# A change to a kernel

A Trainium2 kernel in raw Bass. Each change is traced through the code before it is run; then its result is given, and at the end why.

## The inputs

From the reference program:

~~~python
kernel_name = 'mk_gnn_resnorm_d4_gnn_r8_f2c5f4'
~~~

The reference program's inputs, by name, type and shape:

~~~text
x: float32 [12500, 64]
src: int32 [200000]
dst: int32 [200000]
edge_attr_64: float32 [200000, 64]
edge_type_8: int32 [200000]
edge_weight: float32 [200000]
L0_gnn_W_self: float32 [64, 64]
L0_gnn_W_neigh: float32 [64, 64]
L0_gnn_bias: float32 [64]
L1_gnn_W1: float32 [64, 64]
L1_gnn_b1: float32 [64]
L1_gnn_W2: float32 [64, 64]
L1_gnn_b2: float32 [64]
L2_gnn_W: float32 [64, 128]
L2_gnn_b: float32 [64]
L2_gnn_gamma: float32 [64]
L2_gnn_beta: float32 [64]
L3_gnn_W_self: float32 [64, 64]
L3_gnn_b_self: float32 [64]
L3_gnn_W: float32 [8, 64, 64]
L3_gnn_att_src: float32 [8, 64]
L3_gnn_att_dst: float32 [8, 64]
L3_gnn_bias: float32 [8, 64]
~~~

## The kernel

This version passes the check below. Parts that the changes do not touch are left out, as marked.

~~~python
import concourse.bass as bass
from concourse import mybir
from contextlib import ExitStack
N, E, D, R = 12500, 200000, 64, 8
P, S = 128, 8
GE = P * S
G = -(-E // GE)
EP = G * GE
Q = 4
IT = G // Q
W = 128
NW = -(-N // W)
NP = NW * W
FW = 32
BT = 7
NB = NW // BT
BC = BT * W
# ... lines 18 to 20 left out
HROW = 72
T = EP // P
SG = G // 2
CH = 14
NCH = G // CH
CR = CH * R
H = 64
L = GE + 2 * H
LB = L + 8
LAG = 2 * CH + 4
BODY = 2 * CH
# ... lines 32 to 42 left out
def program(nc, x, src_p, dst_p, type_p, weight_p, dst_f, type_f, dst_c, dst_w, type_w, edge_attr, weights, out):
# ... lines 44 to 46 left out
    x1_d, x2_d, x3_d = dram("x1_d", (NP, D)), dram("x2_d", (NP, D)), dram("x3_d", (NP, D))
    rel_d = dram("rel_d", (NP * R, HROW))
    he_d = dram("he_d", (G, P, S * HROW))
# ... lines 50 to 52 left out
    with ExitStack() as ctx:
        sb = lambda n, s, d=f32: ctx.enter_context(nc.sbuf_tensor(n, s, d))
        ps = lambda n, s: ctx.enter_context(nc.psum_tensor(n, s, f32))
        sem = lambda n: ctx.enter_context(nc.semaphore(n))
        ident, iota = sb("ident", [128, 128]), sb("iota", [128, W])
        fine_col, node_col = sb("fine_col", [128, NP // FW]), sb("node_col", [128, NW])
        half_col = sb("half_col", [128, 2 * NW])
        rel_col = sb("rel_col", [128, R])
# ... lines 61 to 64 left out
        sdw, brow = sb("sdw", [2 * D, 2 * R]), sb("brow", [1, HROW])
        ident_b = sb("ident_b", [HROW + 1, HROW])
        eps_col, root_table = sb("eps_col", [128, 1]), sb("root_table", [128, NS_ROOTS])
        idx = sb("idx", [P, Q, S], i32)
        gat = sb("gat", [P, Q, S, HROW])
        ea = sb("ea", [P, Q, S, D])
        msg = sb("msg", [P, 2, S, HROW])
        oh = sb("oh", [P, 2, S, W])
        dstf, edge_w, typef = [sb(n, [P, G + 1, S]) for n in ("dstf", "edge_w", "typef")]
        trip, trip_s = sb("trip", [128, T * 3]), sb("trip_s", [128, T * 3])
        drow, oht = sb("drow", [128, 2, GE], i16), sb("oht", [128, S * W], bf16)
        toh, sel, sel2 = sb("toh", [P, 2, S, R]), sb("sel", [P, S, 2, 3 * R]), sb("sel2", [P, S, 2])
        own_rel, own_group = sb("own_rel", [CR, 1]), sb("own_group", [CR, CH])
        rec = sb("rec", [P, S * CH])
        sum_t = sb("sum_t", [128, NP + W - FW])
# ... lines 80 to 87 left out
        xs, xt = sb("xs", [128, 2, BT, D]), sb("xt", [128, 2, BC])
        work = sb("work", [128, 4 * LB])
        def part_of(buf, at, *shape):
# ... lines 91 to 93 left out
            flat, names = buf[:, at:at + size], "abc"[:len(shape)]
# ... lines 95 to 101 left out
        tight = lambda buf, n: buf[:, :, :, :].rearrange("p q s c -> p (q s c)")[:, 0:n * S * D]\
            .rearrange("p (q s d) -> p q s d", q=n, s=S)
        got, msg_d = tight(gat, Q), tight(msg, 2)
        pair_of = lambda buf, k, s: buf[:, k, s:s + 2, :].rearrange("p s d -> p (s d)")
# ... lines 106 to 113 left out
        self_h = [part_of(buf, 0, BT, R, D) for buf in (trip, trip_s)]
        self_y = [part_of(buf, BT * R * D, BT, D) for buf in (trip, trip_s)]
        hst = sum_t[:, 0:2 * BT * R * HROW].rearrange("p (u t r c) -> p u t r c", u=2, t=BT, r=R)
# ... lines 117 to 120 left out
        hre = ea[:, :, :, :].rearrange("p q s d -> p (q s d)")[:, 0:2 * S * HROW]
        hre = hre.rearrange("p (u s c) -> p u s c", u=2, s=S)
        spread_of = lambda buf, at, n: buf[0:P, at:at + n * (CH + 2) * R].rearrange("p (s g r) -> p s g r", s=n, r=R)
        wide_most = spread_of(xs[:, :, :, :].rearrange("p u t d -> p (u t d)"), 0, S - 1)
        wide_last = spread_of(trip, 4328, 1)
        wide = [wide_most[:, s, :, :] for s in range(S - 1)] + [wide_last[:, 0, :, :]]
# ... lines 127 to 132 stand in the diff
        any_mask, any_val = [sum_t[:, k * HE:(k + R) * HE].rearrange("p (r e) -> p r e", r=R) for k in (8, 16)]
        any_dst = drow[:, 0, 0:HE]
        any_max, any_self = dtab[:, :, 0:R], dtab[:, :, R:2 * R]
        any_den = part_of(trip_s, 0, NW, R)
        any_col = trip_s[:, NW * R:(NW + 1) * R].unsqueeze(1)
        any_row = ea[0:1, 0, :, :].rearrange("a s d -> a (s d)")[:, 0:HE]
        p_all = ps("p_all", [128, 4, 512])
        p_sum, p_tr = p_all[:, 0:2, :], p_all[:, 2:4, :]
        p_a, p_b = ps("p_a", [128, 2, 512]), ps("p_b", [128, 2, 512])
        p_tr_flat = p_tr[:, :, :].rearrange("p a c -> p (a c)")
        cont = p_all[0:CR, 1:4, :].rearrange("p a c -> p (a c)")[:, 0:LB]
        numbers = p_b[0:P, 1, 512 - W:512]
        turn_bank = {4: [p_tr[:, 0, :], p_tr[:, 1, :]], 5: [p_a[:, 0, :], p_b[:, 1, :]]}
        h_bank = {4: [p_a[:, 0, :], p_a[:, 1, :], p_b[:, 0, :], p_b[:, 1, :]],
                  5: [p_sum[:, 0, :], p_sum[:, 1, :], p_tr[:, 0, :], p_tr[:, 1, :]]}
        sd_bank = [p_sum[:, k, 0:(BT + 1 - k) // 2 * 2 * R].rearrange("p (t c) -> p t c", c=2 * R) for k in range(2)]
        y_bank = [p_a[:, 1, 0:4 * HROW].rearrange("p (t c) -> p t c", c=HROW),
                  p_b[:, 0, 0:3 * HROW].rearrange("p (t c) -> p t c", c=HROW)]
# ... lines 151 to 154 left out
        s_key, s_keyst, s_zero = sem("s_key"), sem("s_keyst"), sem("s_zero")
# ... lines 156 to 161 left out
        s_pre, s_msg = sem("s_pre"), sem("s_msg")
# ... lines 163 to 167 left out
        s_drused, s_shifted = sem("s_drused"), sem("s_shifted")
        s_near, s_scores, s_laid, s_evict = sem("s_near"), sem("s_scores"), sem("s_laid"), sem("s_evict")
        s_leaky = sem("s_leaky")
        s_gap, s_exp, s_parts, s_back = sem("s_gap"), sem("s_exp"), sem("s_parts"), sem("s_back")
        s_alpha, s_alphad, s_falls = sem("s_alpha"), sem("s_alphad"), sem("s_falls")
# ... lines 173 to 185 left out
        s_sqrt_in, s_sqrt = sem("s_sqrt_in"), sem("s_sqrt")
        roots_upto = {0: 0, 1: 2 * NB, 3: 3 * NB, 5: 4 * NB}
        s_y = {n: sem(f"s_y{n}") for n in (0, 1, 3, 4, 5)}
        s_yst = [sem(f"s_yst{u}") for u in range(2)]
        s_yfree = {n: sem(f"s_yfree{n}") for n in (0, 1, 3, 4, 5)}
        s_table = sem("s_table")
        s_bn, s_bnr = sem("s_bn"), sem("s_bnr")
        s_h, s_hc = [[sem(f"{n}{k}") for k in range(4)] for n in ("s_h", "s_hc")]
        s_sd, s_block, s_redo, s_go = sem("s_sd"), sem("s_block"), sem("s_redo"), sem("s_go")
        s_more = sem("s_more")
        s_vch, s_pch = sem("s_vch"), sem("s_pch")
        s_turn = sem("s_turn")
        every_pass = [*s_idx, *s_gat, *s_free, *s_ea, *s_hest, *s_held, s_pre, s_msg, *s_oh[0], *s_oh[1], *s_oh[2],
                      *s_oh[3], *s_oh[5], *s_agg, *s_sum.values(), s_scan_copy, *s_drow, s_drused, s_shifted,
                      s_near, s_scores, s_laid, s_evict, s_leaky, s_gap, s_exp, s_parts, s_back, s_alpha, s_more, s_zero,
                      *s_xs, *s_xfree, *s_tr.values(), *s_stage.values(), *s_mid.values(), *s_act.values(), *s_mm,
                      s_sqrt_in, s_sqrt, *s_y.values(), *s_yst, *s_yfree.values(), s_table, s_bn, s_bnr,
                      *s_h, *s_hc, s_sd, s_block]
        block = ctx.enter_context(nc.Block())
        class Chain:
            def __init__(self, eng, s):
                self.eng, self.s, self.n = eng, s, 0
            def start(self):
                self.eng.sem_clear(self.s)
# ... lines 210 to 221 left out
        def wait_for(eng, s, v):
            if isinstance(v, int):
                eng.wait_ge(s, v)
            else:
                wait_reg(eng, s, v)
        def behind_the_gather(eng, step):
# ... lines 228 to 233 left out
            for t in range(G - BODY, G + LAG):
                step(t // BODY, t % BODY, t)
        def behind_the_pass(eng, step, more=0):
# ... lines 237 to 241 left out
            for i in range(CH + SETTLE + more):
                step(G // BODY - 2, 2 * BODY + i)
        def block_of(it, c):
            if c < CH + SETTLE:
                return None, None, None
            k, j = (c - CH - SETTLE) // CH, (c - CH - SETTLE) % CH
# ... lines 248 to 252 left out
        def chunk_of(it, i):
            return it * 2 + (i // CH - 1), i % CH
        def group_windows(eng, table, g):
            v = eng.value_load(win[0:1, table, bass.ds(g, 1)], min_val=0, max_val=(NW * G << 16) - 1)
            return eng.snap((v >> 7) & 511), eng.snap((v & 127) + 1), eng.snap(v >> 16)
        def within(v, most):
            return nc.s_assert_within(v, 0, most, skip_runtime_bounds_check_because=(
                "a group's last window holds its largest dst, which is below NP"))
# ... lines 261 to 263 left out
        def two_step(eng, first, second):
            def snap(v):
                return v if isinstance(v, int) else eng.snap(v)
            first(0, 0, 0)
            with eng.Fori(0, NI - 1) as it:
                first(it, 1, snap(it * 2 + 1))
                second(it, 0, snap(it * 2))
                first(snap(it + 1), 0, snap(it * 2 + 2))
                second(it, 1, snap(it * 2 + 1))
            first(NI - 1, 1, NB - 1)
# ... lines 274 to 277 left out
        def turned_tile(u, t):
            return xt[half(t), u, (t // 2) * W:(t // 2 + 1) * W]
# ... lines 280 to 283 left out
        def rows(table, b):
            return table[bass.ds(b * BC, BC), :].rearrange("(t p) d -> p t d", p=W)
        def of_group(buf, g):
            return buf[:, bass.ds(g, 1), :].rearrange("p a s -> p (a s)")
        def bc(ap, *shape):
            return ap.to_broadcast(list(shape))
        def by_tile(ap, width):
            return bc(ap.unsqueeze(2), P, S, width)
# ... lines 292 to 298 left out
        def _(sp):
# ... lines 300 to 302 left out
            sp.dma_start(edge_w[:, 0:G, :].rearrange(flat), weight_p.rearrange(flat)).then_inc(s_load[2], 16)
# ... lines 304 to 317 left out
            sp.dma_start(ident_b[HROW:HROW + 1, :], brow[0:1, :]).then_inc(s_patch, 16)
# ... lines 319 to 332 left out
            def dense_io(n):
# ... lines 334 to 352 left out
                def give(u, it, b, last=False):
                    if n == 2:
                        return
                    wait = wait_reg if not isinstance(b, int) else (lambda e, s, v: e.wait_ge(s, v))
# ... lines 357 to 397 left out
            def pass_io(n):
                def io(it, c):
# ... lines 400 to 418 left out
                    if n < 2 and j == 13:
                        wait_for(sp, s_yst[u], it * 16 + 16 * ((d - CH - SETTLE) // CH // 2 + 1 + NI * stored[n]))
# ... lines 421 to 441 left out
            def near(k):
                sp.dma_start(near_dst_i[:, 0:L], dst_w[bass.ds(k * CR, CR), :]).then_inc(s_near, 16)
                sp.dma_start(near_type_i[:, 0:L], type_w[bass.ds(k * CR, CR), :]).then_inc(s_near, 16)
# ... lines 445 to 447 left out
            sp.wait_ge(s_zero, 3)
            for u in range(2):
                dst_row(u, u)
            def feed(it, i, lo):
                t = it * BODY + i
                a, lo_a = t - LAG, lo - LAG
                if 0 <= lo_a + 1 < G:
                    if lo_a >= 1:
                        wait_for(sp, s_msg, a + 2 * G)
                    if lo_a + 1 >= G - Q:
                        sp.wait_ge(s_free[(lo_a + 1) % Q], 4 * IT + 1)
                    reload((i + 1) % 2, a + 1)
                if lo + 2 < G:
                    wait_for(sp, s_drused, t + 1)
# ... lines 462 to 467 left out
                if j == 2 and CH <= lo < G + CH:
                    if lo >= 2 * CH:
                        wait_for(sp, s_back, k)
                    near(k)
            behind_the_gather(sp, feed)
            with sp.If(out_of_order(sp)):
# ... lines 474 to 478 left out
                sp.dma_start(edge_w[:, 0:G, :].rearrange(flat), weight_p.rearrange(flat)).then_inc(s_any_dma, 16)
# ... lines 480 to 500 left out
                sp.wait_ge(s_zero, 3)
                for u in range(2):
                    dst_row(u, u)
                with sp.Fori(0, IT - 1) as it:
                    for q in range(Q):
                        wait_reg(sp, s_drused, it * Q + (q + 1))
                        dst_row(q % 2, it * Q + (q + 2))
                        refill(3, q, it, key_d)
                for q in range(Q - 2):
                    sp.wait_ge(s_drused, G - Q + q + 1)
# ... lines 511 to 516 left out
                for k in range(3):
                    with sp.Fori(0, G) as g:
                        for h in range(2):
# ... lines 520 to 531 left out
                            if k == 2:
                                sp.dma_start(alpha_d[bass.ds(e, HE)].unsqueeze(0), any_row).then_inc(s_any_dma, 16)
                                sp.wait_ge(s_any_dma, 80)
                sp.dma_start(edge_w[:, 0:G, :], alpha_d.rearrange("(g p s) -> p g s", g=G, p=P)).then_inc(s_alphad, 16)
# ... lines 536 to 546 left out
        def _(pool):
# ... lines 548 to 552 left out
            nc.gpsimd.iota(iota[:, :], pattern=[[1, W]], base=0, channel_multiplier=0, **exact).then_inc(s_const, 1)
# ... lines 554 to 559 left out
            nc.gpsimd.iota(rel_col[:, :], pattern=[[1, R]], base=0, channel_multiplier=0, **exact).then_inc(s_const, 1)
# ... lines 561 to 597 left out
        def _(act):
# ... lines 599 to 606 left out
            nc.scalar.activation(sum_t[0:D + 2, :], bc(blank[0:D + 2, :], D + 2, NP + W - FW), ACT.Copy).then_inc(s_again_exp, 1)
            def stage_in(n, width):
                def copies(it, u, b):
# ... lines 610 to 614 left out
                    nc.scalar.activation(xt[0:D, u, :], p_tr_flat[0:D, 0:BC], ACT.Copy).then_inc(s_stage[n], 1)
                return copies
            def take_turned(n, u, b):
                pairs = BT // 2 * W
                wait_reg(act, s_tr[n], b + 1)
                nc.scalar.activation(xt[:, u, 0:pairs], turn_bank[n][u][:, 0:pairs], ACT.Copy)
                nc.scalar.activation(xt[0:D, u, pairs:pairs + W], turn_bank[n][u][0:D, pairs:pairs + W], ACT.Copy)\
# ... lines 622 to 646 left out
            def hidden_rows(u, b):
                wait_for(act, s_mid[1], b + 1)
                for h, bank in ((0, p_a), (1, p_b)):
                    ins = nc.scalar.activation(xt[0:D, u, h * HB:(h + 1) * HB], bank[0:D, 0, 0:HB], ACT.Relu,
# ... lines 651 to 666 left out
            def turn2(u, b):
                wait_for(act, s_mm[2], b + 1)
                wait_for(act, s_tr[2], b + 3)
                nc.scalar.activation(stage[0:D + 1, u, :], p_tr_flat[0:D + 1, 0:BC], ACT.Copy)\
# ... lines 671 to 677 left out
            def layers34():
# ... lines 679 to 686 left out
                act.wait_ge(s_zero, 1)
# ... lines 688 to 690 left out
                def even_tiles(it, u, b):
                    wait_reg(act, s_yfree[4], b + 1)
                    for t in range(0, BT, 2):
                        k, count = h_slot(4, t, b)
                        wait_reg(act, s_h[k], count)
                        nc.scalar.activation(hst[:, u, t, :, 0:D], h_bank[4][k].rearrange("p (r d) -> p r d", r=R), ACT.Copy)\
# ... lines 697 to 700 left out
                act.wait_ge(s_zero, 2)
# ... lines 702 to 704 left out
                act.wait_ge(s_zero, 3)
# ... lines 706 to 710 left out
            def landed(it, i):
                q, t = i % Q, it * BODY + i
                wait_for(act, s_gat[q], it * (128 * BODY // Q) + 128 * (i // Q + 1 + 3 * IT))
                act.dma_start(he_d[bass.ds(t, 1), :, :].rearrange("a p e -> (a p) e"),
                              gat[:, q, :, :].rearrange("p s c -> p (s c)")).then_inc(s_hest[q], 16)
                nc.scalar.activation(score[0:P, bass.ds(t + 1, 1), 0, :].rearrange("p a s -> p (a s)"),
                                     gat[:, q, :, D], ACT.Copy).then_inc(s_scan_copy, 1)
# ... lines 718 to 727 stand in the diff
                ins.then_inc(s_msg, 1)
            to_chunk = lambda buf, at, n: buf[:, at:at + n].rearrange("q (p s) -> q p s", s=S)
            of_turned = lambda bank: bank.rearrange("q (s p) -> q p s", s=S)
            def evict_scores(k):
                wait_for(act, s_laid, k * 2 + 1)
                nc.scalar.activation(to_chunk(edge_s, H, GE), of_turned(p_tr_flat[0:CR, :]), ACT.Copy)
                nc.scalar.activation(to_chunk(edge_s, 0, H), of_turned(p_a[0:CR, 0, 0:H]), ACT.Copy)
                nc.scalar.activation(to_chunk(edge_s, H + GE, H), of_turned(p_a[0:CR, 0, H:2 * H]), ACT.Copy)\
                    .then_inc(s_evict, 1)
            def exponents(k):
                wait_for(act, s_gap, k * 2 + 1)
                nc.scalar.activation(edge_s[:, 0:L], edge_s[:, 0:L], ACT.Exp, scale=-1.0).then_inc(s_exp, 1)
                wait_for(act, s_gap, k * 2 + 2)
                nc.scalar.activation(self_s[:, H:H + GE], self_s[:, H:H + GE], ACT.Exp, scale=-1.0).then_inc(s_exp, 1)
            def store_and_weigh(it, i, lo):
                if LAG <= lo:
                    weigh(it, i, lo - LAG)
                if lo < G:
                    landed(it, i)
                if 1 <= lo <= G:
                    free_slot(*((it, i - 1) if i else (it - 1, BODY - 1)))
                k, j = chunk_of(it, i)
                if CH <= lo < G + CH:
# ... lines 751 to 754 left out
            with act.If(out_of_order(act)):
# ... lines 756 to 759 left out
                with act.Fori(0, IT) as it:
                    for q in range(Q):
                        wait_reg(act, s_pre, it * Q + (q + 1))
                        nc.scalar.activation(msg[:, q % 2, :, 0:D], ea[:, q, :, :], ACT.Relu).then_inc(s_msg, 1)
                        wait_reg(act, s_msg, it * Q + (G + q + 1))
                        act.sem_inc(s_free[q], 1)
                def hidden(it, u, b):
                    wait_reg(act, s_mid[1], b + 1)
                    for h, bank in ((0, p_a), (1, p_b)):
                        ins = nc.scalar.activation(xt[0:D, u, h * HB:(h + 1) * HB], bank[0:D, u, 0:HB], ACT.Relu,
# ... lines 770 to 772 left out
                with act.Fori(0, NI) as it:
                    for u in range(2):
                        b = act.snap(it * 2 + u)
                        wait_reg(act, s_mm[2], b + 1)
                        wait_reg(act, s_tr[2], b + 3)
                        nc.scalar.activation(stage[0:D + 1, u, :], p_tr_flat[0:D + 1, 0:BC], ACT.Copy)\
                            .then_inc(s_stage[2], 1)
                layers34()
                with act.Fori(0, IT) as it:
                    for q in range(Q):
                        t = act.snap(it * Q + q)
# ... lines 784 to 786 left out
                        nc.scalar.activation(score[0:P, bass.ds(t + 1, 1), 0, :].rearrange("p a s -> p (a s)"),
                                             gat[:, q, :, D], ACT.Copy).then_inc(s_scan_copy, 1)
# ... lines 789 to 792 left out
                nc.scalar.activation(any_den, any_self, ACT.Exp).then_inc(s_exp, 1)
                for k in range(2):
                    with act.Fori(0, G) as g:
                        _, cnt, cum = group_windows(act, 1, g)
                        for h in range(2):
                            with act.Fori(0, cnt) as i:
                                wait_reg(act, s_any_gap[k], cum * 2 + cnt * h + i + 1)
                                nc.scalar.activation(any_val, any_val, ACT.Exp).then_inc(s_any_exp[k], 1)
            act.wait_ge(s_sum[5], 1)
            turned_in, root = stage_in(5, HROW), roots(5, 1)
# ... lines 803 to 813 left out
        def _(pe):
            pe.wait_ge(s_const, 2)
            pe.wait_ge(s_cols, 1)
            for c in range(6):
                for a in range(2):
                    at, bank = (c % 2) * G + a * SG, p_b[0:1, 0, :] if c > 3 else p_a[0:1, c // 2, :]
# ... lines 820 to 832 left out
            def sum_pass(n, width, ready, lhs):
                with pe.Fori(0, IT) as it:
                    for q in range(Q):
                        _, cnt, cum = group_windows(pe, 0, it * Q + q)
                        ready(it, q)
                        with pe.Fori(0, cnt) as k:
                            for s in range(S):
                                if s % (S // 2) == 0:
                                    pe.wait_ge(s_oh[n][s // (S // 2)], cum + k + 1)
# ... lines 842 to 912 left out
            def add_up_pairs(n, it, c, rows_of):
# ... lines 914 to 918 left out
                for s in range(0, S, 2):
                    if s % (S // 2) == 0:
                        wait_for(pe, s_oh[n][s // (S // 2)], t + 1)
                    ins = nc.tensor.matmul(p_sum[:, c % 2, 0:2 * W], rows_of(s),
# ... lines 923 to 925 left out
            def turn_block(n, it, c, u, b):
                wait_for(pe, s_xs[u], it * 16 + 16 * ((c - CH - SETTLE) // CH // 2 + 1 + NI * n))
                wait_for(pe, s_stage[n], b + 1)
                transposes(n, D, lambda t: xs[:, u, t, :])
            def pass0(it, c):
                j, b, u = block_of(it, c)
                if live(c):
                    add_up(0, it, c, D + 2, lambda s: msg[:, c % 2, s, 0:D + 2])
                if c == 7:
                    any_falls()
                if c == CH:
# ... lines 937 to 939 left out
                if j == 3:
                    wait_for(pe, s_stage[0], b + 2)
                    wait_for(pe, s_xfree[0], b + 2)
                    for t in range(BT):
                        nc.tensor.matmul(p_a[:, 0, t * D:(t + 1) * D], tile(xt, u, t, D + 1), wt["ws65"][:, :],
                                         start=True, stop=True)
                        ins = nc.tensor.matmul(p_b[:, 0, t * 66:(t + 1) * 66], tile(stage, u, t, 66), wn66[:, :],
                                               start=True, stop=True)
                    ins.then_inc(s_mm[0], 1)
            def pass1(it, c):
# ... lines 950 to 954 left out
                if j == 3:
                    wait_for(pe, s_stage[1], b + 2)
                    wait_for(pe, s_xfree[1], b + 2)
                    for h, bank in ((0, p_a), (1, p_b)):
# ... lines 959 to 963 left out
                if j == 5:
                    wait_for(pe, s_act[1], b + 1)
                    for t in range(BT):
                        ins = nc.tensor.matmul(p_a[:, 0, t * D:(t + 1) * D], tile(xt, u, t, D + 1),
                                               wt["w2b"][:, :], start=True, stop=True)
                    ins.then_inc(s_mm[1], 1)
            def pass2(it, c):
                j, b, u = block_of(it, c)
                if j == 3:
# ... lines 973 to 975 left out
                    for h, bank in ((0, p_a), (1, p_b)):
# ... lines 977 to 989 left out
            def layer3():
                with pe.Fori(0, NI) as it:
                    for u in range(2):
                        b = pe.snap(it * 2 + u)
                        wait_reg(pe, s_mid[3], b + 3)
                        wait_reg(pe, s_xfree[3], b + 1)
                        for t in range(BT):
                            ins = nc.tensor.transpose(p_b[:, u, t * D:(t + 1) * D], tile(xt, u, t, D), ident[0:D, 0:D])
# ... lines 998 to 1008 left out
            def look(t):
                first, cnt, cum = group_windows(pe, 2, t)
                with pe.Fori(0, cnt) as k:
                    wait_reg(pe, s_oh[3][0], cum + k + 1)
                    w = within(first + k * 2, 2 * NW - 1)
                    table = dtab3.rearrange("p w v c k r -> p (w v) (c k r)")[:, bass.ds(w, 1), :]
                    table = table.rearrange("p a e -> p (a e)")
                    for s in range(S):
                        ins = nc.tensor.matmul(p_sum[:, 0, s * 6 * R:(s + 1) * 6 * R], oht_tile[:, :, s], table,
                                               start=True, stop=True)
# ... lines 1019 to 1025 stand in the diff
                ins.then_inc(s_agg[4], 1)
            def turned(to, some_wide, at, some):
                row = some_wide[:, at:at + CH, :].rearrange("p g r -> p (g r)")
                return nc.tensor.matmul(to, row, some, start=True, stop=True)
            def lay_scores(k):
                wait_for(pe, s_scores, k + 1)
                for s in range(S):
# ... lines 1033 to 1038 left out
                ins.then_inc(s_laid, 1)
            def lay_self(k):
                wait_for(pe, s_leaky, k + 1)
                for s in range(S):
                    ins = turned(p_tr_flat[0:CR, s * P:(s + 1) * P], wide_self[:, s, :, :], 0, ident[:, :])
                ins.then_inc(s_laid, 1)
            def back(buf, o):
                part = buf[:, H:H + GE].rearrange("q (p s) -> q p s", s=S)
                for s in range(S):
                    ins = nc.tensor.matmul(p_a[0:P, 1, o + s * CH:o + (s + 1) * CH], part[:, :, s], own_group[:, :],
                                           start=True, stop=True)
                return ins
            def back_exponents(k):
                wait_for(pe, s_exp, k * 2 + 1)
                back(edge_s, 0)
            def back_sums(k):
                wait_for(pe, s_parts, k + 1)
                back(near_dst, S * CH).then_inc(s_back, 1)
            def look_and_sum(it, i, lo):
                t = it * BODY + i
                if lo < G:
                    look(pe.snap(t) if not isinstance(it, int) else t)
                if lo >= LAG:
                    aggregate(t - LAG, i % 2)
                k, j = chunk_of(it, i)
                if j == 1 and 2 * CH <= lo < G + 2 * CH:
                    back_sums(k - 1)
                if CH <= lo < G + CH:
                    for at, piece in ((2, lay_scores), (4, lay_self), (12, back_exponents)):
                        if j == at:
                            piece(k)
            behind_the_gather(pe, look_and_sum)
            with pe.If(out_of_order(pe)):
                pe.sem_inc(s_redo, 1)
                pe.wait_ge(s_go, 1)
                sum_pass(0, D + 2, lambda it, q: wait_reg(pe, s_msg, it * Q + (q + 1)), lambda q, s: msg[:, q % 2, s, 0:D + 2])
                with pe.Fori(0, NI) as it:
                    for u in range(2):
                        b = pe.snap(it * 2 + u)
                        turn_rows(0)(it, u, b)
                        products0(it, u, b)
                sum_pass(1, D, lambda it, q: wait_reg(pe, s_msg, it * Q + (G + q + 1)), lambda q, s: msg[:, q % 2, s, 0:D])
                with pe.Fori(0, NI) as it:
                    for u in range(2):
                        b = pe.snap(it * 2 + u)
# ... lines 1084 to 1088 left out
                with pe.Fori(0, NI) as it:
                    for u in range(2):
                        b = pe.snap(it * 2 + u)
# ... lines 1092 to 1096 left out
                        for h, bank in ((0, p_a), (1, p_b)):
# ... lines 1098 to 1104 left out
                with pe.Fori(0, G) as g:
                    look(g)
# ... lines 1107 to 1111 left out
                sum_pass(5, HROW, lambda it, q: wait_reg(pe, s_msg, it * Q + (2 * G + q + 1)),
                         lambda q, s: msg[:, q % 2, s, :])
            def products5(it, u, b):
                wait_reg(pe, s_stage[5], b + 2)
                wait_reg(pe, s_xfree[5], b + 2)
                for t in range(BT):
                    nc.tensor.matmul(y_bank[t % 2][:, t // 2, :], tile(stage, u, t, HROW + 1), ident_b[:, :],
# ... lines 1119 to 1139 left out
        def _(dve):
# ... lines 1141 to 1156 left out
            vec.memset(xt[D:D + 1, :, :], 1.0)
            vec.memset(msg[:, :, :, D + 1], 1.0).then_inc(s_vconst, 1)
# ... lines 1159 to 1163 left out
            for table, shift in ((0, 5), (1, 7), (2, 6)):
                lo, steps = ends_i[:, 2, :], ends_i[:, 3, :]
                ch(vec.tensor_single_scalar(lo, ends_i[:, 0, :], shift, op=ALU.arith_shift_right))
# ... lines 1167 to 1180 left out
            for table in range(3):
                first, more, before, upto_g = (wrows[:, 2 * table, :], wrows[:, 2 * table + 1, :],
# ... lines 1183 to 1252 left out
            def sum_windows(n, width, g, first, cnt, cum):
                with dve.Fori(0, cnt) as k:
# ... lines 1255 to 1257 left out
                    wait_reg(dve, s_agg[n], cum + k + 1)
                    part = sum_t[0:width, bass.ds(at * FW, W)]
                    vec.tensor_tensor(part, part, p_sum[0:width, 0, 0:W], ALU.add)
            def sum_pass(n, width, prepare, done=None):
# ... lines 1262 to 1264 left out
                with dve.Fori(0, IT) as it:
                    for q in range(Q):
                        g = it * Q + q
                        first, cnt, cum = group_windows(dve, 0, g)
# ... lines 1269 to 1314 left out
            def loaded(n, it, c, u):
                wait_for(dve, s_xs[u], it * 16 + 16 * ((c - CH - SETTLE) // CH // 2 + 1 + NI * n))
            def add_up(n, it, c, width):
# ... lines 1318 to 1322 left out
                part = sum_t[0:width, bass.ds(at * FW, W)]
                return vec.tensor_tensor(part, part, p_sum[0:width, (c - 1) % 2, 0:W], ALU.add)
            def add_up_pairs(n, it, c):
# ... lines 1326 to 1330 left out
                for k in range(2):
                    part = sum_t[half(k), bass.ds(at * FW, W)]
# ... lines 1333 to 1428 left out
            def pass2(it, c):
# ... lines 1430 to 1448 left out
                if j == 0:
                    loaded(2, it, c, u)
# ... lines 1451 to 1453 left out
                    vec.tensor_tensor(xd[:, u, :, 0:D], xs[:, u, :, :], bc(dv.unsqueeze(2), 128, BT, D), ALU.mult)\
# ... lines 1455 to 1458 left out
                if j == 4:
                    vec.tensor_copy(sum_t[0:D, nodes(b, HB)], p_a[0:D, 0, 0:HB])
                    vec.tensor_copy(sum_t[0:D, nodes(b, HB, HB)], p_b[0:D, 0, 0:HB]).then_inc(s_mid[2], 1)
# ... lines 1462 to 1473 left out
            def layers34():
# ... lines 1475 to 1487 left out
                def leaky(it, u, b):
                    wait_reg(dve, s_act[3], b + 1)
                    vec.scalar_tensor_tensor(out=xt[0:D, u, :], in0=stage[0:D, u, :], scalar=0.01,
                                             in1=stage[0:D, u, :], op0=ALU.mult, op1=ALU.max).then_inc(s_mid[3], 1)
                two_step(dve, leaky, finish(3, p_b))
                ch.start()
                dve.wait_ge(s_y[3], NB)
                for u in range(2):
                    ch(vec.memset(hst[:, u, :, :, D + 1:HROW], 0.0))
                dve.sem_inc(s_zero, 1)
                with dve.Fori(0, NI) as it:
                    for u in range(2):
                        b = dve.snap(it * 2 + u)
# ... lines 1501 to 1522 left out
                dve.sem_inc(s_zero, 1)
                for v in range(2):
# ... lines 1525 to 1527 left out
                    for part in range(3):
                        ch(vec.tensor_copy(dtab3[:, :, v, :, part, :], table))
                        if part < 2:
                            ch(vec.tensor_tensor(table, table, dtab3[:, :, v, :, part, :], ALU.subtract))
                ch(vec.memset(trip_flat, 0.0))
                dve.sem_inc(s_zero, 1)
            layers34()
# ... lines 1535 to 1544 stand in the diff
                    ch2 = Chain(dve, s_vch)
                    ch2.start()
                    w = dve.snap(within(first + k * 2, 2 * NW - 1))
                    vec.tensor_scalar(oht[:, :], drow[:, u, :], half_col[:, bass.ds(w, 1)], None,
                                      ALU.is_equal).then_inc(s_oh[3][0], 1)
                    meanwhile()
                    wait_reg(dve, s_agg[3], cum + k + 1)
# ... lines 1552 to 1568 stand in the diff
            def add_sums(a, at):
                wait_for(dve, s_agg[4], a + 1)
                part = sum_t[0:HROW, bass.ds(at * FW, W)]
                ch(vec.tensor_tensor(part, part, p_b[0:HROW, 0, 0:W], ALU.add))
            mid = slice(H, H + GE)
            def widen(k):
                by_rel = lambda at, n, c, s, to: bc(score[0:P, bass.ds(k * CH + at, n), c, s:to].rearrange("p g s -> p s g")
                                                    .unsqueeze(3), P, to - s, n, R)
                ch.add(vec.tensor_copy(wide_most, by_rel(0, CH + 2, 0, 0, S - 1)))
                ch.add(vec.tensor_copy(wide_last, by_rel(0, CH + 2, 0, S - 1, S)))
                ch(vec.tensor_copy(wide_self, by_rel(1, CH, 1, 0, S)))
                dve.sem_inc(s_scores, 1)
            def breaks(k):
                ch.add(vec.memset(cont[:, 0:1], 0.0))
                ch.add(vec.memset(cont[:, L:L + 1], 0.0))
                ch(vec.tensor_tensor(cont[:, 1:L], near_dst_i[:, 1:L], near_dst_i[:, 0:L - 1], ALU.is_equal))
                ch(vec.tensor_scalar(cont[:, 0:L + 1], cont[:, 0:L + 1], 1.0, BREAK, ALU.subtract, ALU.mult))
            def others(k):
                wait_for(dve, s_near, k * 32 + 32)
                ch(vec.tensor_scalar(best[:, 0:L], near_type_i[:, 0:L], own_rel[:, 0:1], -BREAK, ALU.not_equal, ALU.mult))
            def own_scores(k):
                wait_for(dve, s_evict, k + 1)
                for at, n, bank in ((H, GE, p_tr_flat[0:CR, :]), (0, H, p_a[0:CR, 0, 0:H]), (H + GE, H, p_a[0:CR, 0, H:2 * H])):
                    part = edge_s[:, at:at + n].rearrange("q (p s) -> q s p", s=S)
                    ch.add(vec.scalar_tensor_tensor(out=part, in0=part, scalar=0.2, in1=bank.rearrange("q (s p) -> q s p", s=S),
                                                    op0=ALU.mult, op1=ALU.max))
                ch.wait()
                dve.sem_inc(s_leaky, 1)
                ch(vec.tensor_tensor(edge_s[:, 0:L], edge_s[:, 0:L], best[:, 0:L], ALU.add))
            def own_self(k):
                wait_for(dve, s_laid, k * 2 + 2)
                by_column = lambda buf: buf[:, mid].rearrange("q (p s) -> q s p", s=S)
# ... lines 1601 to 1611 left out
            def gaps(k):
                vec.scalar_tensor_tensor(out=edge_s[:, 0:L], in0=best[:, 0:L], scalar=-BREAK / 16, in1=edge_s[:, 0:L],
                                         op0=ALU.max, op1=ALU.subtract).then_inc(s_gap, 1)
                vec.scalar_tensor_tensor(out=self_s[:, mid], in0=best[:, mid], scalar=-BREAK / 16, in1=self_s[:, mid],
                                         op0=ALU.max, op1=ALU.subtract).then_inc(s_gap, 1)
            def factors(k):
                ch(vec.tensor_scalar(cont[:, 0:L + 1], cont[:, 0:L + 1], 1.0 / BREAK, 1.0, ALU.mult, ALU.add))
            def sum_so_far(k):
                wait_for(dve, s_exp, k * 2 + 1)
# ... lines 1621 to 1624 left out
            def own_sums(k):
                wait_for(dve, s_exp, k * 2 + 2)
                ch(vec.tensor_tensor(near_dst[:, mid], near_dst[:, mid], self_s[:, mid], ALU.add))
                vec.scalar_tensor_tensor(out=near_dst[:, mid], in0=near_type_i[:, mid], scalar=own_rel[:, 0:1],
                                         in1=near_dst[:, mid], op0=ALU.is_equal, op1=ALU.mult).then_inc(s_parts, 1)
            def weights(k):
                wait_for(dve, s_back, k + 1)
                ch(vec.reciprocal(rec[:, :], p_a[0:P, 1, S * CH:2 * S * CH]))
                grouped = lambda v: v.rearrange("p (s g) -> p g s", s=S)
# ... lines 1634 to 1653 stand in the diff
                if 2 * CH <= lo < G + 2 * CH:
                    for at_step, piece in ((0, own_sums), (2, weights)):
                        if j == at_step:
                            piece(k - 1)
                if CH <= lo < G + CH:
                    pieces = {1: (widen,), 3: (others,), 4: (own_scores,), 5: (own_self,), 6: (with_self,), 7: (breaks,),
# ... lines 1660 to 1665 left out
            add_sums(G - 1, within(group_windows(dve, 0, G - 1)[0], (NP - 1) // FW))
            vec.memset(r1[:, :], 0.0).then_inc(s_sum[4], 1)
            def any_order(k):
                with dve.Fori(0, G) as g:
                    first, cnt, cum = group_windows(dve, 1, g)
                    for h in range(2):
# ... lines 1672 to 1677 left out
                        wide = lambda row: bc(row.unsqueeze(1), 128, R, HE)
                        with dve.Fori(0, cnt) as i:
                            w = dve.snap(within(first + i, NW - 1))
                            node = lambda table: table[:, bass.ds(w, 1), :]
                            column = lambda table: bc(node(table).rearrange("p a r -> p (a r)").unsqueeze(2), 128, R, HE)
# ... lines 1683 to 1685 left out
                            ch2(vec.tensor_tensor(any_mask, wide(any_type), bc(rel_col[:, :].unsqueeze(2), 128, R, HE),
# ... lines 1687 to 1694 left out
                            else:
# ... lines 1696 to 1698 left out
                                wait_reg(dve, s_any_exp[k - 1], cum * 2 + cnt * h + i + 1)
# ... lines 1700 to 1713 left out
            def again(it, q, g):
                wait_reg(dve, s_held[q % 2], it * 32 + 16 * (q // 2 + 1))
                ch.start()
                ch(vec.tensor_tensor(toh[:, 0, :, :], by_tile(of_group(typef, g), R),
                                     bc(rel_col[0:P, :].unsqueeze(1), P, S, R), ALU.is_equal))
                alpha = of_group(edge_w, g)
                vec.tensor_tensor(msg[:, q % 2, :, D:HROW], toh[:, 0, :, :], by_tile(alpha, R), ALU.mult)
                vec.tensor_tensor(msg[:, q % 2, :, 0:D], gat[:, q % 2, :, 0:D], by_tile(alpha, D), ALU.mult)\
# ... lines 1722 to 1724 left out
            with dve.If(out_of_order(dve)):
# ... lines 1726 to 1730 left out
                ch.add(vec.memset(xt[D:D + 1, :, :], 1.0))
                ch(vec.memset(msg[:, :, :, D + 1], 1.0))
                sum_pass(0, D + 2, weighted)
                with dve.Fori(0, NI) as it:
                    for u in range(2):
                        b = dve.snap(it * 2 + u)
                        ch.start()
                        wait_reg(dve, s_mm[0], b + 3)
                        own, nb = bank(p_a, u, D), bank(p_b, u, D + 2)
# ... lines 1740 to 1742 left out
                        ch(vec.tensor_tensor(ya[:, :, :], nb[:, :, 0:D], bc(r1[:, :].unsqueeze(2), 128, BT, D), ALU.mult))
                        ch(vec.tensor_tensor(ya[:, :, :], ya[:, :, :], own, ALU.add))
# ... lines 1745 to 1750 left out
                        ch(vec.tensor_tensor(ya[:, :, :], ya[:, :, :], bc(r1[:, :].unsqueeze(2), 128, BT, D), ALU.mult))
# ... lines 1752 to 1760 left out
                def add_sums(it, u, b):
                    wait_reg(dve, s_tr[1], b + 1)
                    vec.tensor_tensor(stage[0:D, u, :], p_tr_flat[0:D, 0:BC], sum_t[0:D, nodes(b)], ALU.add)\
                        .then_inc(s_stage[1], 1)
                two_step(dve, add_sums, finish(1, p_a))
# ... lines 1766 to 1768 left out
                def scale_rows(it, u, b):
# ... lines 1770 to 1773 left out
                    vec.tensor_tensor(xd[:, u, :, 0:D], xs[:, u, :, :], bc(dv.unsqueeze(2), 128, BT, D), ALU.mult)\
# ... lines 1775 to 1777 left out
                def keep_h(it, u, b):
                    wait_reg(dve, s_mm[2], b + 3)
                    vec.tensor_copy(sum_t[0:D, nodes(b, HB)], p_a[0:D, u, 0:HB])
                    vec.tensor_copy(sum_t[0:D, nodes(b, HB, HB)], p_b[0:D, u, 0:HB]).then_inc(s_mid[2], 1)
                two_step(dve, scale_rows, keep_h)
                layers34()
                dve.wait_ge(s_table, 4)
# ... lines 1785 to 1791 stand in the diff
                ch(vec.memset(dtab[:, :, :], NO_EDGE))
                any_order(0)
                ch.start()
                ch(vec.tensor_tensor(any_max, any_max, any_self, ALU.max))
                ch(vec.tensor_tensor(any_self, any_self, any_max, ALU.subtract))
                dve.sem_inc(s_again_exp, 1)
                dve.wait_ge(s_exp, 1)
# ... lines 1799 to 1804 left out
                sum_pass(5, HROW, again)
# ... lines 1806 to 1808 left out
            vec.memset(stage[D:HROW + 1, :, :], 1.0).then_inc(s_sum[5], 1)
            def scale_self(it, u, b, behind=None, settled=None):
                ch.start()
                wait_reg(dve, s_mid[5], b + 1)
                for k in range(2):
                    ch.add(vec.tensor_scalar(self_w[:, k:BT:2, :], y_bank[k][:, :, D:HROW], -1.0, 1.0, ALU.mult, ALU.add))
# ... lines 1815 to 1819 left out
                for t in range(BT):
                    k, count = h_slot(5, t, b)
                    wait_reg(dve, s_h[k], count)
                    vec.tensor_tensor(self_h[u][:, t, :, :], h_bank[5][k].rearrange("p (r d) -> p r d", r=R),
                                      bc(self_w[:, t, :].unsqueeze(2), 128, R, D), ALU.mult)\
# ... lines 1825 to 1830 left out
            rows5 = lambda r: bc(r[:, :].unsqueeze(2), 128, BT, D)
# ... lines 1832 to 1854 left out
            with dve.Fori(1, NI) as it:
                b = dve.snap(it * 2)
                scale_self(it, 0, b, dve.snap(b - 1), dve.snap(b - 2))
                scale_self(it, 1, dve.snap(b + 1), b, dve.snap(b - 1))
# ... lines 1859 to 1863 left out
def kernel(**inputs):
# ... lines 1865 to 1880 left out
    dst_h, kind_h = around(dst, (-1, 2 * NP)), around(kind, (0, 0))
    windows = lambda a: np.repeat(np.stack([a[g * GE:g * GE + L] for g in range(G)]), R, axis=0)
# ... lines 1883 to 1904 left out
~~~

## The check

Each version is built for the chip and then run in the instruction-level simulator with its race detector on. The run must end, and the outputs must be finite and agree with the reference within bounds. A version can fail by a data race, a semaphore race, a deadlock, NaN or inf, wrong values, a read of memory that it has not written, or a refusal by the build. The simulator fills memory that was never written with NaN and refuses most reads of bytes that still belong to an earlier tile. The race detector takes semaphore waits and drains, with what follows from them, as order. Queue order serves between TensorE's matmuls and transposes, except in the row-tile case below; on another engine it does not order a compute instruction's write after an earlier compute instruction's read, whatever the distance. It also counts as data races, when nothing orders them, two engines on one PSUM bank and 32-partition quadrant, reads included; two matmuls from different row tiles of one tiling mode into one bank and quadrant; and two Pool instructions in which different Q7 cores both read or both write the same 16 partitions, the cores being counted from each operand's start partition. A wait on an engine's compute instruction covers its earlier compute instructions. Most reads of SBUF or PSUM bytes last written under another tensor's name are refused, padding included.

## Change 1, to the kernel above

~~~diff
--- before.py
+++ after.py
@@ -127,6 +127,7 @@
         wide_self = ea[:, :, :, :].rearrange("p q s d -> p (q s d)")[:, 2 * S * HROW:2 * S * HROW + S * CR]
         wide_self = wide_self.rearrange("p (s g r) -> p s g r", s=S, r=R)
         oht_tile = oht[:, :].rearrange("n (p s) -> n p s", s=S)
+        mask14, share14 = [xt[:, k, :].rearrange("p (g s r) -> p g s r", g=CH, s=S) for k in range(2)]
         any_cut = [sum_t[:, k * HE:(k + 1) * HE] for k in range(24)]
         any_score, any_self_row, any_type_i = any_cut[0], any_cut[1], any_cut[3].bitcast(i32)
         any_type, any_off, any_alpha = any_cut[4], any_cut[6], any_cut[7]
@@ -718,10 +719,11 @@
             def weigh(it, i, lo_a):
                 a, u = it * BODY + (i - LAG), i % 2
                 if lo_a % CH == 0:
-                    wait_for(act, s_alpha, it * 2 + ((i - LAG) // CH + 1))
+                    wait_for(act, s_more, it * 2 + ((i - LAG) // CH + 1))
                 wait_for(act, s_held[u], it * (8 * BODY) + 16 * ((i - LAG) // 2 + 1))
                 if lo_a >= 2:
                     wait_for(act, s_agg[4], a - 1)
+                nc.scalar.activation(msg[:, u, :, D:HROW], share14[:, lo_a % CH, :, :], ACT.Copy)
                 for s in range(S):
                     ins = nc.scalar.activation(msg[:, u, s, 0:D], hre[:, u, s, 0:D], ACT.Identity,
                                                scale=edge_w[:, bass.ds(a, 1), s])
@@ -1019,7 +1021,6 @@
                     ins.then_inc(s_agg[3], 1)
             def aggregate(a, u):
                 wait_for(pe, s_msg, a + (2 * G + 1))
-                wait_for(pe, s_more, a + 1)
                 for s in range(S):
                     ins = nc.tensor.matmul(p_b[0:HROW, 0, 0:W], msg[:, u, s, :], oh[:, u, s, :],
                                            start=(s == 0), stop=(s == S - 1))
@@ -1535,10 +1536,12 @@
             dve.wait_ge(s_table, 4)
             ch.add(vec.tensor_copy(numbers, iota[0:P, :]))
             ch(vec.memset(sum_t[0:HROW, :], 0.0))
-            def look(t, u, loaded, meanwhile):
-                first, cnt, cum = group_windows(dve, 2, t)
+            def own_type(t):
                 ch(vec.tensor_tensor(toh[:, 0, :, :], by_tile(of_group(typef, t), R),
                                      bc(rel_col[0:P, :].unsqueeze(1), P, S, R), ALU.is_equal))
+                return toh[:, 0, :, :]
+            def look(t, u, loaded, own, windows, meanwhile):
+                first, cnt, cum = windows
                 wait_for(dve, s_drow[u], loaded)
                 wait_for(dve, s_scan_copy, t + 1)
                 with dve.Fori(0, cnt) as k:
@@ -1552,17 +1555,24 @@
                     ch2(vec.tensor_tensor(
                         sel[:, :, :, :].rearrange("p s c (k r) -> p s (c k) r", k=3),
                         p_sum[0:P, 0, 0:S * 6 * R].rearrange("p (s c r) -> p s c r", s=S, c=6),
-                        bc(toh[:, 0, :, :].unsqueeze(2), P, S, 6, R), ALU.mult))
+                        bc(own.unsqueeze(2), P, S, 6, R), ALU.mult))
                     ch2(vec.tensor_reduce(out=sel2[:, :, :], in_=sel[:, :, :, :], op=ALU.add, axis=AX.X))
                     part = score[0:P, bass.ds(t + 1, 1), :, :].rearrange("p a c s -> p s (a c)")
                     ch2(vec.tensor_tensor(part, part, sel2[:, :, :], ALU.add))
                 dve.sem_inc(s_drused, 1)
                 ch.start()
-            def shares(a, u):
-                ch(vec.tensor_tensor(toh[:, 1, :, :], by_tile(of_group(typef, a), R),
-                                     bc(rel_col[0:P, :].unsqueeze(1), P, S, R), ALU.is_equal))
-                vec.tensor_tensor(msg[:, u, :, D:HROW], toh[:, 1, :, :], by_tile(of_group(edge_w, a), R), ALU.mult)\
-                    .then_inc(s_more, 1)
+            def chunk_of_groups(buf, a):
+                return buf[:, bass.ds(a, CH), :].rearrange("p g s -> p (g s)")
+            def chunk_masks(t):
+                ch(vec.tensor_tensor(mask14.rearrange("p g s r -> p (g s) r"),
+                                     bc(chunk_of_groups(typef, t).unsqueeze(2), P, CH * S, R),
+                                     bc(rel_col[0:P, :].unsqueeze(1), P, CH * S, R), ALU.is_equal))
+            def chunk_shares(a):
+                of_relation = share14.rearrange("p g s r -> p r (g s)")
+                for r in range(R):
+                    ins = vec.scalar_tensor_tensor(out=of_relation[:, r, :], in0=chunk_of_groups(typef, a), scalar=float(r),
+                                                   in1=chunk_of_groups(edge_w, a), op0=ALU.is_equal, op1=ALU.mult)
+                ins.then_inc(s_more, 1)
             def one_hot(a, u, at):
                 for h in range(2):
                     half_one_hot(u, a, at, h)
@@ -1634,20 +1644,36 @@
                 vec.tensor_tensor(edge_w[:, bass.ds(k * CH, CH), :], grouped(p_a[0:P, 1, 0:S * CH]), grouped(rec[:, :]),
                                   ALU.mult).then_inc(s_alpha, 1)
                 wait_for(dve, s_alpha, k + 1)
+            known, looked = {}, {}
+            def first_of(a):
+                return within(group_windows(dve, 0, a)[0], (NP - 1) // FW)
             def look_share_and_scan(it, i, lo):
                 t, u = it * BODY + i, i % 2
                 a, lo_a = t - LAG, lo - LAG
+                snapped = lambda v: v if isinstance(it, int) else dve.snap(v)
+                if i == 0:
+                    known.clear()
+                    looked.clear()
                 ch.start()
                 if lo_a >= 1:
-                    add_sums(a - 1, within(group_windows(dve, 0, a - 1)[0], (NP - 1) // FW))
-                if lo_a >= 0:
-                    shares(a, u)
-                ahead = lambda: None
-                if 0 <= lo_a + 1 < G:
-                    at = within(group_windows(dve, 0, a + 1)[0], (NP - 1) // FW)
-                    ahead = lambda: one_hot(a + 1, 1 - u, at)
+                    add_sums(a - 1, known.pop(lo_a - 1) if lo_a - 1 in known else first_of(a - 1))
+                if lo_a >= 0 and lo_a % CH == 0:
+                    chunk_shares(snapped(a))
+                if lo < G and lo % CH == 0:
+                    chunk_masks(snapped(t))
+                if 0 <= lo_a + 1 < G and lo_a + 1 not in known:
+                    known[lo_a + 1] = first_of(a + 1)
+                def ahead():
+                    if 0 <= lo_a + 1 < G:
+                        one_hot(a + 1, 1 - u, known[lo_a + 1])
+                    if i + 1 < BODY:
+                        if lo + 1 < G:
+                            looked[lo + 1] = group_windows(dve, 2, t + 1)
+                        if 0 <= lo_a + 2 < G:
+                            known[lo_a + 2] = first_of(a + 2)
                 if lo < G:
-                    look(dve.snap(t) if not isinstance(it, int) else t, u, it * (8 * BODY) + 16 * (i // 2 + 1), ahead)
+                    windows = looked.pop(lo) if lo in looked else group_windows(dve, 2, t)
+                    look(snapped(t), u, it * (8 * BODY) + 16 * (i // 2 + 1), mask14[:, lo % CH, :, :], windows, ahead)
                 else:
                     ahead()
                 k, j = chunk_of(it, i)
@@ -1785,7 +1811,8 @@
                 with dve.Fori(0, G // 2) as it:
                     for u in range(2):
                         ch.start()
-                        look(dve.snap(it * 2 + u), u, it * 16 + 16, lambda: None)
+                        t = dve.snap(it * 2 + u)
+                        look(t, u, it * 16 + 16, own_type(t), group_windows(dve, 2, t), lambda: None)
                 vec.memset(r1[:, :], 0.0).then_inc(s_sum[4], 1)
                 ch.start()
                 dve.wait_ge(s_alphad, 32)
~~~

### Trace

1. Hunks in order.
 - Setup: adds `mask14, share14` as views of `xt[:, 0, :]` and `xt[:, 1, :]`, each 896 columns cut as 14 × 8 × 8.
 - ACT `weigh`: the chunk wait moves from `s_alpha` to `s_more`, and a Copy writes `msg[:, u, :, D:HROW]` from `share14`.
 - PE `aggregate`: loses the wait `s_more >= a + 1`.
 - DVE `look`: the mask `toh[:, 0]` moves to `own_type`, and `own` and `windows` become arguments.
 - DVE `shares` becomes `chunk_masks` and `chunk_shares`; `s_more` now rises once per 14 groups.
 - DVE step: window registers are kept in `known` and `looked`, loaded one step ahead inside `ahead`.
 - Redo branch: calls `own_type(t)` and `group_windows(dve, 2, t)` explicitly.

2. Shapes. G = 196, LAG = 32, BODY = 28 and CH = 14. BC = 7 × 128 = 896 = 14·8·8, so both views fit exactly with no new SBUF.
 - `chunk_of_groups` gives [128, 112]; the last chunk starts at 182 and ends at 196, inside G + 1 = 197.
 - `of_relation[:, r, :]` is [128, 112] with a step of 8 floats: g steps 64 and s steps 8, so (g s) merges.
 - `own` is [P, 8, 8], broadcast to [P, 8, 6, 8]. ACT copies [128, 8, 8] to [128, 8, 8]. All new operands are in SBUF and fp32 by the default of `sb`; these are ordinary VectorE and ScalarE forms.

3. Is `xt` free when `chunk_masks` first writes it at t = 0? Its last earlier users are layer 4: ACT `take_turned` and the PE products.
 - PE products end in `h_bank[4]`; ACT waits `s_h[k]` before evicting to `hst`, a view of `sum_t`. The stores to `rel_d` read `hst`.
 - DVE then does `dve.wait_ge(s_table, 4)` and `vec.memset(sum_t[0:HROW, :], 0.0)`, which already needs those stores finished. The products precede the evictions and the ACT writes precede the products, so the same chain covers `xt`. The increments of `s_table` are left out; the `sum_t` memset needs the same order.

4. Does anyone later need old `xt` contents, such as the ones row `xt[D:D+1]`? Layer 4 already overwrites columns 0 to 383 of that row through `xt[:, u, 0:pairs]`, so a complete ones row is gone before this pass. Layer 5 fills `xt` again by `stage_in` and `take_turned`, and its ones come from `vec.memset(stage[D:HROW + 1, :, :], 1.0)`. The redo branch restores the row with `ch.add(vec.memset(xt[D:D + 1, :, :], 1.0))`.
 - ACT's layer-5 writes come behind `act.wait_ge(s_sum[5], 1)`, a DVE increment after every mask read. ACT's own share reads are ordered through `s_msg`, `s_agg[4]` and DVE's last `add_sums(G - 1, ...)`.

5. Wait values of `s_more`. The value is `it * 2 + ((i - LAG) // CH + 1)`.
 - a = 0: t = 32, it = 1, i = 4, −28 // 14 = −2, value 1. DVE made one `chunk_shares`.
 - a = 14: t = 46, i = 18, value 2 − 1 + 1 = 2.
 - a = 28: t = 60, it = 2, i = 4, value 3.
 - a = 182: t = 214, it = 7, i = 18, value 14 − 1 + 1 = 14, and there are 14 chunks in all.
 The counts agree, and BODY = 2·CH keeps `lo_a % CH` right when a body is traced for a runtime `it`.

6. `edge_w` under the moved wait. `weights(0)` runs at t = 30 (k = 1, j = 2) and ends with `wait_for(dve, s_alpha, k + 1)`; `chunk_shares(0)` runs at t = 32. The next pair is t = 44 and t = 46. DVE's reads are therefore ordered after the write. ACT, which also reads `scale=edge_w[...]`, gets the order through `s_more`, incremented after that DVE wait.

7. Can DVE overwrite `share14` while ACT still reads it? At a = 14, `add_sums(13, ...)` waits `s_agg[4] >= 14`. PE's aggregate 13 waited `s_msg >= 13 + 393`, which ACT raises after the Copy for group 13. The eight disjoint DVE writes come after that wait, so the overwrite is ordered. The last of the eight carries the increment, and a wait on it covers the other seven.

8. `mask14` is read only by DVE, inside `ch2(...)`, whose calls wait for completion; `chunk_masks` also goes through `ch(...)`. That closes both directions without leaning on queue order, which would not make a same-engine read-after-write safe on VectorE, as the Trainium skill's VectorE page warns. At t = 14 the t = 13 reads have completed. `ch2.start()` clears `s_vch` after every prior `ch` has been waited for; `chunk_shares` does not touch that semaphore.

9. `msg[:, u, :, D:HROW]` changes writer from DVE to ACT. `wait_for(act, s_agg[4], a - 1)` stands before the Copy, so for a = 2 aggregate 0 has finished. For a = 0 and 1, earlier passes' reads lie before the layer 3 and 4 waits such as `act.wait_ge(s_zero, 3)`. PE's remaining `s_msg` wait is on a later ACT instruction of the same `weigh`, so it covers the Copy. The removed PE wait protected nothing else.

10. Deadlock? ACT step 46 begins with the `s_more >= 2` wait. DVE step 46 reaches `chunk_shares` after needing only aggregate 13, which depends on ACT step 45. `landed(46)` is needed only later, in DVE's `look`. No cycle forms.

11. Cached windows. `known[x]` is loaded at lo_a = x − 2, used for the one-hot at x − 1 and popped for the sum at x + 1. `looked[lo + 1]` is used in the next step. Both clear at i = 0 and nothing is stored ahead at i = 27, so no register crosses a loop back-edge: at i = 0 `first_of(a - 1)`, `first_of(a + 1)` and `group_windows(dve, 2, t)` are reloaded. In the tail, lo = 195 stores no `looked[196]`, and lo ≥ 196 calls `ahead()` directly.

12. Are those registers set when used? `meanwhile()` stands inside `with dve.Fori(0, cnt)`, so the loads happen inside a runtime loop and the values are used after it. `cnt` is `(v & 127) + 1`, at least 1, so the body runs. More than one trip would reload the same values. Whether the builder lets a snapped value outlive its loop, and how many registers it grants, is not shown; the live count is a few window values.

13. Redo branch: `own_type(t)` follows `ch.start()` and waits through `ch`; it returns `toh[:, 0]`, as the old code used.

14. Weighing. No ordering, count or shape fault was found. The riskiest access is `share14` being rewritten each chunk while ACT reads it; `add_sums(a - 1, ...)` with its `s_agg[4]` wait closes that. The remaining doubt is the build's treatment of registers snapped inside the inner loop. The forecast is that the version passes.

Verdict before the run: it passes the check (chance of passing: 77 in 100).

### Result

The version failed with a data race.

~~~text
RaceCondition: Single-core race (core 0)
READ(oh) without proper synchronization with prior op WRITE(oh) which is DVE instruction #5336, but this READ is only synchronized with DVE instructions through #5335.
Prior Instruction I-41428 : DVE TensorScalarPtr out=[dt.float32@oh_set:[[2048, 128], [1, 512]]] in=[dt.float32@dstf_set+1312:[[1576, 128], [1, 4], [0, 128]], dt.float32@fine_col_set:R[DVE_tmp_41435][[392, 128], [1, 1]], dt.float32@p_b_set+896:[[1024, 128], [0, 4], [1, 128]]] op0=AluOpType.subtract reverse0=False op1=AluOpType.is_equal reverse1=False apply_transpose=False is_tensor_scalar_addr=False is_scalar_tensor_tensor=True is_tensor_tensor_scan=False negate_second_output=False 
Current Instruction I-20155 :  PE Matmult wait:S[s_msg]>=557 out=[dt.float32@p_b_set:[[1024, 72], [1, 128]]] in=[dt.float32@oh_set:[[2048, 128], [1, 128]], dt.float32@msg_set:[[1152, 128], [1, 72]]] start_tensor_calc=True stop_tensor_calc=False tile_size=(128, 128) tile_position=(0, 0) 
~~~

## Trying a fix

The refused read is a matmul of `aggregate`: `s_msg >= 557` is a + 393, so a = 164, t = 196, the first step without `look`. `one_hot(164, 0, ...)` wrote `oh` at t = 195 inside `ahead`, after the `oht` comparison whose `s_oh[3][0]` PE's own `look` waited for. That explains DVE #5336 against #5335. While lo < G, the next `look` supplies the missing order; afterwards only the removed `wait_for(pe, s_more, a + 1)` did, so step 9 was wrong that it protected nothing. It also kept matmul a from overwriting the `p_b` sums that `add_sums(a - 1, ...)` reads. A repair must tell PE once per group that both are done. `s_more` can do so again: inside a chunk, DVE raises it after the completed `add_sums`, which follows `one_hot(a)`; the last share raises it otherwise. ACT's count must follow.

~~~diff
--- before.py
+++ after.py
@@ -720,5 +720,5 @@
                 a, u = it * BODY + (i - LAG), i % 2
                 if lo_a % CH == 0:
-                    wait_for(act, s_more, it * 2 + ((i - LAG) // CH + 1))
+                    wait_for(act, s_more, a + 1)
                 wait_for(act, s_held[u], it * (8 * BODY) + 16 * ((i - LAG) // 2 + 1))
                 if lo_a >= 2:
@@ -1022,4 +1022,5 @@
             def aggregate(a, u):
                 wait_for(pe, s_msg, a + (2 * G + 1))
+                wait_for(pe, s_more, a + 1)
                 for s in range(S):
                     ins = nc.tensor.matmul(p_b[0:HROW, 0, 0:W], msg[:, u, s, :], oh[:, u, s, :],
@@ -1660,4 +1661,6 @@
                 if lo_a >= 0 and lo_a % CH == 0:
                     chunk_shares(snapped(a))
+                elif lo_a >= 0:
+                    dve.sem_inc(s_more, 1)
                 if lo < G and lo % CH == 0:
                     chunk_masks(snapped(t))
~~~

Each group now raises `s_more` once, 196 in all, and PE waits for a + 1 before using `oh` and `p_b`. Group 0 is covered by the last share, queued after `one_hot(0, ...)`; later increments follow a completed `add_sums`. ACT waits for 1, 15, 29 and so on. The next increment needs aggregate a, itself behind PE's wait, so no semaphore race or cycle appears. The remaining risk is a second fault in the tail or layer 5, hidden so far. Chance of passing: 88 in 100.

The patched version passed the check.

The run confirms that a per-group `s_more` closes the reported race and uncovers no second fault; the patched version was not run on a chip. It cures the fault. It gives up the change's removal of the PE wait and its single increment per chunk, but keeps the chunked masks, shares and cached windows. In the try, "afterwards only the removed" is too strong: in change 1 the chunk-start `s_more` through ACT also covers groups 168 and 182, and the `s_leaky` wait of `lay_self(13)` covers the one-hot of group 169, though not the read by `add_sums(168, ...)`.

## Why change 1 failed

The rule comes from the check: TensorE may read bytes that VectorE wrote only behind a wait that follows that write, and may overwrite bytes that VectorE reads only behind a wait that follows the read. Before the change, `shares(a)` raised `s_more` after `one_hot(a)` and the completed `add_sums(a - 1, ...)`, so `wait_for(pe, s_more, a + 1)` covered both.

A chip is exposed too (not run): at t = 196 nothing printed makes PE wait for that one-hot before `aggregate`, and in later tail steps the chunk-start `s_more`, through ACT, and a few waits of the score pieces do not cover every group. The `s_parts` and `s_scores` waits do not help: each stands after its own step's `aggregate`, and DVE writes the next group's one-hot after the increment that the wait counts. It could use a stale one-hot or overwrite an unadded sum, and the PSUM page says such same-bank overlap raises `PSUM_COLLISION`.

The trace in hindsight. Step 9 failed: "The removed PE wait protected nothing else." It considered only the new writer of `msg` and never listed aggregate's other operands, `oh[:, u, s, :]` and `p_b[0:HROW, 0, 0:W]`, both of which DVE also accesses.

Step 11 reached "lo ≥ 196 calls `ahead()` directly" but checked registers alone. The printed guard `if lo < G:` before PE's `look` shows that the accidental cover through `s_oh[3][0]` ends there. Tracing a = 164 would have left `s_msg` as aggregate's only wait, with no new chunk wait in front of it.

Step 14's "No ordering, count or shape fault was found" falls with it, and so does its choice of `share14` as the riskiest access. The chunk counts in step 5 are right, but they show the weakness: one `s_more` increment per 14 groups cannot order each group's one-hot. The patched version therefore counts groups again while the shares stay chunked.

To carry over. When a per-group semaphore becomes per-chunk and a consumer's wait is dropped, list every operand of that consumer and every earlier instruction the old wait covered. Then recheck the drain steps where a neighbouring stage and its waits no longer run.
